# A change to a kernel

A Trainium2 kernel in Tile for eight cores. Each change is traced through the code before it is run; then its result is given, and at the end why.

## The inputs

From the reference program:

~~~python
kernel_name = 'mk_adaln_d1_jaxref_r4_faec64'
~~~

The reference program's inputs, by name, type and shape, before any split over the cores:

~~~text
L0_attn_x: bfloat16 [4, 1024, 1024]
L0_attn_wq_w: bfloat16 [1024, 1024]
L0_attn_wq_b: bfloat16 [1024]
L0_attn_wk_w: bfloat16 [1024, 256]
L0_attn_wk_b: bfloat16 [256]
L0_attn_wv_w: bfloat16 [1024, 256]
L0_attn_wv_b: bfloat16 [256]
L0_attn_wo_w: bfloat16 [1024, 1024]
L0_attn_wo_b: bfloat16 [1024]
L0_ffn_router_w: bfloat16 [4, 1024]
L0_ffn_A: bfloat16 [4, 16, 1024]
L0_ffn_B: bfloat16 [4, 1024, 16]
L0_c: bfloat16 [4, 1024]
L0_wmod: bfloat16 [1024, 6144]
~~~

## The kernel

This version passes the check below. Lines that stand in the diff are not repeated here, as marked.

~~~python
import contextlib
import math
import numpy as np
# ... lines 4 to 9 stand in the diff
ALU = mybir.AluOpType
AF = mybir.ActivationFunctionType
# ... lines 12 to 23 stand in the diff
    wq, wk, wv, wo = (ins["L0_attn_w%s_w" % k] for k in "qkvo")
    bq, bk, bv, bo = (ins["L0_attn_w%s_b" % k] for k in "qkvo")
# ... lines 26 to 45 stand in the diff
        ident = cst.tile([128, 128], F16, name="ident")
# ... lines 47 to 91 stand in the diff
        nc.vector.tensor_scalar_add(sil[:], sil[:], 1.0)
        nc.vector.reciprocal(sil[:], sil[:])
        silh = cst.tile([32, 128], F16, name="silh")
        nc.vector.tensor_mul(silh[:], sil[:], csb[:])
        tp = psM.tile([128, 32], F16, tag="m", name="tp")
        nc.tensor.transpose(tp[:], silh[:], ident[0:32, 0:32])
# ... lines 98 to 116 stand in the diff
        )
# ... lines 118 to 129 stand in the diff
            nc.vector.bn_stats(st[:, 1], src[:, 512:1024])
            mv = wrk.tile([128, 2], F32, name="mv", tag="mv")
            nc.vector.bn_aggr(mv[:], st[:].rearrange("p a b -> p (a b)"))
            lnv = wrk.tile([128, 1], F32, name="lnv", tag="lnv")
            nc.scalar.activation(lnv[:], mv[:, 1:2], AF.Ln, bias=epsv[:])
# ... lines 135 to 303 stand in the diff
            s = {}
            def o_transpose():
                ps = psM.tile([128, 8, 128], F16, tag="m", name="otp")
                for c in range(8):
                    nc.tensor.transpose(ps[:, c], osb[:, t, c * 128 : (c + 1) * 128], ident[:])
                s["oT"] = wrk.tile([128, 8, 128], F16, name="oT", tag="oT")
                nc.vector.tensor_copy(s["oT"][:], ps[:])
                s["x1"] = wrk.tile([128, 1024], F32, name="x1", tag="x1")
            def proj(nh):
                ps = psM.tile([128, 512], F32, tag="m", name="wops")
                for c in range(8):
                    nc.tensor.matmul(ps[:], s["oT"][:, c], wog[:, c, nh * 512 : (nh + 1) * 512], start=(c == 0), stop=(c == 7))
                nc.vector.tensor_add(s["x1"][:, nh * 512 : (nh + 1) * 512], ps[:], xb[:, t, nh * 512 : (nh + 1) * 512])
            def ln2():
                s["xh"] = wrk.tile([128, 1024], F16, name="xh2", tag="xh2")
                layernorm(s["x1"][:], s["xh"][:])
            def h_transpose():
                ps = psM.tile([128, 8, 128], F16, tag="m", name="htp")
                for c in range(8):
                    nc.tensor.transpose(ps[:, c], s["xh"][:, c * 128 : (c + 1) * 128], ident[:])
                s["hT"] = wrk.tile([128, 8, 128], F16, name="hT2", tag="hT2")
                nc.vector.tensor_copy(s["hT"][:], ps[:])
            def mid():
                ps = psM.tile([128, 68], F32, tag="m", name="mips")
                for c in range(8):
                    nc.tensor.matmul(ps[:], s["hT"][:, c], ARM[:, c], start=(c == 0), stop=(c == 7))
                ml = wrk.tile([128, 72], F32, name="ml", tag="ml")
                nc.vector.memset(ml[:, 68:72], -3.0e38)
                nc.vector.tensor_add(ml[:, 0:68], ps[:], abias[:])
                top = wrk.tile([128, 8], F32, name="top", tag="top")
                nc.vector.max(top[:], ml[:, 64:72])
                nm = wrk.tile([128, 1], F32, name="nm", tag="nm")
                nc.vector.tensor_scalar_mul(nm[:], top[:, 0:1], -1.0)
                ex = wrk.tile([128, 4], F32, name="ex", tag="ex")
                nc.scalar.activation(ex[:], ml[:, 64:68], AF.Exp, bias=nm[:])
                gt = wrk.tile([128, 4, 1], F32, name="gt", tag="gt")
                gs = wrk.tile([128, 1], F32, name="gs", tag="gs")
                nc.vector.scalar_tensor_tensor(
                    gt[:].rearrange("p e o -> p (e o)"), ml[:, 64:68], top[:, 1:2], ex[:], ALU.is_ge, ALU.mult, accum_out=gs[:]
                )
                nc.vector.reciprocal(gs[:], gs[:])
                mg = wrk.tile([128, 4, 16], F16, name="mg", tag="mg")
                nc.vector.scalar_tensor_tensor(
                    mg[:], ml[:, 0:64].rearrange("p (e r) -> p e r", r=16), gs[:], gt[:].to_broadcast([128, 4, 16]), ALU.mult, ALU.mult
                )
                ps2 = psM.tile([64, 128], F16, tag="m", name="mgps")
                nc.tensor.transpose(ps2[:], mg[:].rearrange("p e r -> p (e r)"), ident[:])
                s["mg"] = wrk.tile([64, 128], F16, name="mgT", tag="mgT")
                nc.vector.tensor_copy(s["mg"][:], ps2[:])
            def delta(nh):
                ps = psM.tile([128, 512], F32, tag="m", name="dps")
# ... lines 355 to 380 stand in the diff
~~~

## The check

Each version is built for the chip and then run in the instruction-level simulator with its race detector on. The run must end, and the outputs must be finite and agree with the reference within bounds. A version can fail by a data race, a semaphore race, a deadlock, NaN or inf, wrong values, a read of memory that it has not written, or a refusal by the build. The simulator fills memory that was never written with NaN and refuses most reads of bytes that still belong to an earlier tile. Tile gives a tile its slot at its first write; tiles of one tag take their slots in the order in which the code first writes them, while other ready work may be reordered; a deadlock over slots is found when the kernel is built.

## Change 1, to the kernel above

~~~diff
--- before.py
+++ after.py
@@ -4,6 +4,7 @@
 import concourse.bass as bass
 import concourse.tile as tile
 from concourse import mybir
+from concourse.libnrt import PhysicalAddress, get_dma_mask_from_physical, logical_to_physical_core_id
 F32 = mybir.dt.float32
 F16 = mybir.dt.float16
 BF16 = mybir.dt.bfloat16
@@ -12,12 +13,19 @@
 AX = mybir.AxisListType
 PSUM = bass.MemoryType.PSUM
 EXP_SHIFT = -72.0
-CHUNKS = [(0, 256), (256, 256)]
+CHUNKS = [(0, 256), (256, 128), (384, 128)]
+ENGINES_SAME, ENGINES_CROSS = 16, 8
 def input_shard_spec():
     return {
-        "L0_attn_x": (("core_a", "core_b"), None, None),
+        "L0_attn_x": (("core_a", "core_b"), "hbm", None),
         "L0_wmod": (None, ("core_a", "core_b", "hbm")),
     }
+def _peer(arm, rank):
+    phys = logical_to_physical_core_id(arm.logical - arm.logical % 8 + rank, arm.node_id_4)
+    me = int(arm) % 128
+    pa = PhysicalAddress.from_phys(phys, node_id=arm.node_id_4)
+    mask = get_dma_mask_from_physical(me, phys)
+    return {"pid": pa.pnc, "routing_id": pa.rid, "dma_engine_mask": mask}, bin(mask).count("1")
 def kernel(tc, ins, outs):
     nc = tc.nc
     x, wmod, cin = ins["L0_attn_x"], ins["L0_wmod"], ins["L0_c"]
@@ -26,20 +34,50 @@
     router, A, B = ins["L0_ffn_router_w"], ins["L0_ffn_A"], ins["L0_ffn_B"]
     out = outs[0][:, :, :].rearrange("b s d -> (b s) d")
     groups = [list(range(8))]
+    pool_only = [mybir.EngineType.Pool]
     pid = nc.partition_id()
-    half = pid % 2
     batch = pid // 2
     with (
         tc.sbuf_pool(name="cst", bufs=1) as cst,
         tc.sbuf_pool(name="wrk", bufs=2) as wrk,
-        tc.sbuf_pool(name="ppool", bufs=6) as ppool,
+        tc.sbuf_pool(name="ppool", bufs=10) as ppool,
         tc.tile_pool(name="psS", bufs=3, space=PSUM) as psS,
         tc.tile_pool(name="psO", bufs=1, space=PSUM) as psO,
         tc.tile_pool(name="psM", bufs=1, space=PSUM) as psM,
+        tc.tile_pool(name="dram", bufs=1, space=bass.MemoryType.DRAM) as dram,
         contextlib.ExitStack() as stack,
     ):
         early_cm = tc.sbuf_pool(name="early", bufs=1)
         early = early_cm.__enter__()
+        csb = cst.tile([32, 128], BF16, name="csb")
+        nc.sync.dma_start(csb[:], cin[:, :].rearrange("b (c p) -> (b c) p", p=128))
+        wm = early.tile([128, 8, 768], BF16, name="wm")
+        wmv = wmod[:, :].rearrange("(c p) n -> p c n", p=128)
+        for k in range(4):
+            nc.sync.dma_start(wm[:, 2 * k : 2 * k + 2], wmv[:, 2 * k : 2 * k + 2])
+        xs = cst.tile([128, 4, 1024], BF16, name="xs")
+        xrows = x[0].rearrange("(t p) d -> p t d", p=128)
+        for t in range(4):
+            nc.sync.dma_start(xs[:, t], xrows[:, t])
+        wks = cst.tile([128, 8, 256], BF16, name="wks")
+        nc.sync.dma_start(wks[:], wk[:, :].rearrange("(c p) n -> p c n", p=128))
+        wqs = cst.tile([128, 8, 1024], BF16, name="wqs")
+        wqv = wq[:, :].rearrange("(c p) n -> p c n", p=128)
+        nc.sync.dma_start(wqs[:, :, 0:512], wqv[:, :, 0:512])
+        wvs = cst.tile([128, 8, 256], BF16, name="wvs")
+        nc.sync.dma_start(wvs[:], wv[:, :].rearrange("(c p) n -> p c n", p=128))
+        nc.sync.dma_start(wqs[:, :, 512:1024], wqv[:, :, 512:1024])
+        wos = cst.tile([128, 8, 1024], BF16, name="wos")
+        wov = wo[:, :].rearrange("(cc j f d) n -> j d cc f n", cc=2, j=4, f=4)
+        for j in range(4):
+            for i in range(2):
+                nc.sync.dma_start(wos[32 * j : 32 * j + 32, 4 * i : 4 * i + 4], wov[j, :, i])
+        arows = cst.tile([68, 1024], BF16, name="arows")
+        nc.sync.dma_start(arows[0:64, :], A[:, :, :].rearrange("e r d -> (e r) d"))
+        nc.sync.dma_start(arows[64:68, :], router[:, :])
+        bsb = cst.tile([128, 8, 4, 16], BF16, name="bsb")
+        for e in range(4):
+            nc.sync.dma_start(bsb[:, :, e], B[e].rearrange("(c p) r -> p c r", p=128))
         ident_d = nc.inline_tensor(np.eye(128, dtype=np.float32))
         identf = cst.tile([128, 128], F32, name="identf")
         nc.gpsimd.dma_start(identf[:], ident_d[:])
@@ -47,45 +85,27 @@
         nc.vector.tensor_copy(ident[:], identf[:])
         identb = cst.tile([128, 128], BF16, name="identb")
         nc.vector.tensor_copy(identb[:], identf[:])
+        brow = cst.tile([10, 128], BF16, name="brow")
+        nc.gpsimd.dma_start(
+            brow[0:8, :].rearrange("g (j d) -> g j d", j=4)[0:4], bq[0:512].rearrange("(j f d) -> f j d", j=4, f=4)
+        )
+        nc.gpsimd.dma_start(
+            brow[4:8, :].rearrange("g (j d) -> g j d", j=4), bq[512:1024].rearrange("(j f d) -> f j d", j=4, f=4)
+        )
+        nc.gpsimd.dma_start(brow[8:10, :], bk[:].rearrange("(g p) -> g p", p=128))
+        bvb = cst.tile([128, 256], BF16, name="bvb")
+        nc.gpsimd.dma_start(bvb[:], bv[:].unsqueeze(0).to_broadcast([128, 256]))
+        bob = cst.tile([128, 1024], BF16, name="bob")
+        nc.gpsimd.dma_start(bob[:], bo[:].unsqueeze(0).to_broadcast([128, 1024]))
         shift = cst.tile([128, 1], F32, name="shift")
         nc.vector.memset(shift[:], EXP_SHIFT)
         epsv = cst.tile([128, 1], F32, name="epsv")
         nc.vector.memset(epsv[:], 1e-5)
-        csb = cst.tile([32, 128], BF16, name="csb")
-        nc.sync.dma_start(csb[:], cin[:, :].rearrange("b (c p) -> (b c) p", p=128))
-        wm = early.tile([128, 8, 768], BF16, name="wm")
-        wmv = wmod[:, :].rearrange("(c p) n -> p c n", p=128)
-        nc.sync.dma_start(wm[:, 0:4], wmv[:, 0:4])
-        nc.sync.dma_start(wm[:, 4:8], wmv[:, 4:8])
-        xs = cst.tile([128, 8, 1024], BF16, name="xs")
-        xrows = x[0]
-        own = xrows[bass.ds(half * 512, 512), :].rearrange("(t p) d -> p t d", p=128)
-        oth = xrows[bass.ds(512 - half * 512, 512), :].rearrange("(t p) d -> p t d", p=128)
-        for t in range(4):
-            nc.sync.dma_start(xs[:, t], own[:, t])
-        for t in range(4):
-            nc.sync.dma_start(xs[:, 4 + t], oth[:, t])
-        wks = early.tile([128, 8, 256], BF16, name="wks")
-        nc.scalar.dma_start(wks[:], wk[:, :].rearrange("(c p) n -> p c n", p=128))
-        wvs = early.tile([128, 8, 256], BF16, name="wvs")
-        nc.scalar.dma_start(wvs[:], wv[:, :].rearrange("(c p) n -> p c n", p=128))
-        wqs = early.tile([128, 8, 1024], BF16, name="wqs")
-        nc.scalar.dma_start(wqs[:], wq[:, :].rearrange("(c p) n -> p c n", p=128))
-        brow = cst.tile([10, 128], BF16, name="brow")
-        nc.sync.dma_start(brow[0:8, :], bq[:].rearrange("(g p) -> g p", p=128))
-        nc.sync.dma_start(brow[8:10, :], bk[:].rearrange("(g p) -> g p", p=128))
-        bvb = cst.tile([128, 256], BF16, name="bvb")
-        nc.gpsimd.dma_start(bvb[:], bv[:].unsqueeze(0).to_broadcast([128, 256]))
-        bob = early.tile([128, 1024], BF16, name="bob")
-        nc.gpsimd.dma_start(bob[:], bo[:].unsqueeze(0).to_broadcast([128, 1024]))
-        wos = cst.tile([128, 8, 1024], BF16, name="wos")
-        nc.sync.dma_start(wos[:], wo[:, :].rearrange("(c p) n -> p c n", p=128))
-        arows = early.tile([68, 1024], BF16, name="arows")
-        nc.sync.dma_start(arows[0:64, :], A[:, :, :].rearrange("e r d -> (e r) d"))
-        nc.sync.dma_start(arows[64:68, :], router[:, :])
-        bsb = early.tile([128, 8, 4, 16], BF16, name="bsb")
-        for e in range(4):
-            nc.sync.dma_start(bsb[:, :, e], B[e].rearrange("(c p) r -> p c r", p=128))
+        mall = cst.tile([128, 8, 24], F32, name="mall")
+        KT = [cst.tile([128, 2, 512], F16, name="KT%d" % k) for k in range(2)]
+        V = [[cst.tile([128, 4, 4, 33], F16, name="V%d%d" % (k, i)) for i in range(2)] for k in range(2)]
+        land = dram.tile([3, 8, 128, 1024], BF16, name="land")
+        last = cst.tile([128, 8, 1024], BF16, name="last")
         sil = cst.tile([32, 128], F32, name="sil")
         nc.vector.tensor_scalar(sil[:], csb[:], -80.0, -1.0, ALU.max, ALU.mult)
         nc.scalar.activation(sil[:], sil[:], AF.Exp)
@@ -98,19 +118,21 @@
         silT = cst.tile([128, 4, 8], F16, name="silT")
         nc.vector.tensor_copy(silT[:].rearrange("p b c -> p (b c)"), tp[:])
         mps = psM.tile([128, 6, 4], F32, tag="m", name="mps")
-        for j in range(6):
-            for c in range(8):
+        for c in range(8):
+            for j in range(6):
                 nc.tensor.matmul(
                     mps[:, j, :], wm[:, c, j * 128 : (j + 1) * 128], silT[:, :, c],
-                    start=(c == 0), stop=(c == 7),
+                    start=(c == 0 and j == 0), stop=(c == 7 and j == 5),
                 )
         mloc = cst.tile([128, 24], F32, name="mloc")
         nc.vector.tensor_copy(mloc[:], mps[:].rearrange("p j b -> p (j b)"))
-        mall = cst.tile([128, 8, 24], F32, name="mall")
-        with tc.collective(replica_groups=groups, shared_outs=[mall[:]], sems=1) as cc:
-            (recv,) = cc.sems
-            inc = cc.remote_dma_broadcast_einops(mall[:], mloc[:], remote_sem=recv, repeat="R p f -> S p R f")
-            cc.wait_inc(recv, inc, acquire=[mall[:]])
+        cc = stack.enter_context(tc.collective(
+            replica_groups=groups, sems=9,
+            shared_outs=[mall[:], KT[1][:], V[1][0][:], V[1][1][:], land[:], last[:]],
+        ))
+        s_mod, s_k, s_v, s_y = cc.sems[0], cc.sems[1:3], cc.sems[3:5], cc.sems[5:9]
+        inc = cc.remote_dma_broadcast_einops(mall[:], mloc[:], remote_sem=s_mod, repeat="R p f -> S p R f")
+        cc.wait_inc(s_mod, inc, acquire=[mall[:]])
         mod = cst.tile([128, 48], F32, name="mod")
         nc.vector.tensor_copy(
             mod[:], mall[:].rearrange("p r (j b) -> p (r j) b", b=4)[:, :, bass.ds(batch, 1)].rearrange("p n b -> p (n b)")
@@ -118,12 +140,6 @@
         sa, ca, ga, sb, cb, gb = (mod[:, 8 * v : 8 * v + 8] for v in range(6))
         nc.vector.tensor_scalar_add(ca, ca, 1.0)
         nc.vector.tensor_scalar_add(cb, cb, 1.0)
-        sgn = cst.tile([128, 8], F32, name="sgn")
-        for g_ in (ga, gb):
-            nc.vector.tensor_scalar(sgn[:], g_, 0.0, 2.0, ALU.is_ge, ALU.mult)
-            nc.vector.tensor_scalar_add(sgn[:], sgn[:], -1.0)
-            nc.vector.tensor_mul(g_, g_, sgn[:])
-            nc.vector.scalar_tensor_tensor(g_, g_, 0.25, sgn[:], ALU.max, ALU.mult)
         def layernorm(src, dst):
             st = wrk.tile([128, 2, 6], F32, name="st", tag="st")
             nc.vector.bn_stats(st[:, 0], src[:, 0:512])
@@ -135,169 +151,208 @@
             rstd = wrk.tile([128, 1], F32, name="rstd", tag="rstd")
             nc.scalar.activation(rstd[:], lnv[:], AF.Exp, scale=-0.5)
             nc.vector.tensor_scalar(dst, src, mv[:, 0:1], rstd[:], ALU.subtract, ALU.mult)
-        hT = early.tile([128, 8, 1024], F16, name="hT")
-        for hf in range(2):
-            xh = wrk.tile([128, 4, 1024], F16, name="xh", tag="xh")
-            for t in range(4):
-                layernorm(xs[:, hf * 4 + t], xh[:, t])
-            for cp in range(4):
-                tps = psS.tile([128, 2, 512], F16, tag="s", name="tps")
-                for c2 in range(2):
-                    c = cp * 2 + c2
-                    for t in range(4):
-                        nc.tensor.transpose(tps[:, c2, t * 128 : (t + 1) * 128], xh[:, t, c * 128 : (c + 1) * 128], ident[:])
-                for c2 in range(2):
-                    c = cp * 2 + c2
-                    dst = hT[:, c, hf * 512 : (hf + 1) * 512]
-                    if c2 == 0:
-                        nc.vector.tensor_scalar(dst, tps[:, c2], ca[:, c : c + 1], sa[:, c : c + 1], ALU.mult, ALU.add)
-                    else:
-                        nc.scalar.activation(dst, tps[:, c2], AF.Identity, bias=sa[:, c : c + 1], scale=ca[:, c : c + 1])
+        hT = cst.tile([128, 8, 512], F16, name="hT")
+        xh = early.tile([128, 4, 1024], F16, name="xh")
+        for t in range(4):
+            layernorm(xs[:, t], xh[:, t])
+        for cp in range(4):
+            tps = psS.tile([128, 2, 512], F16, tag="s", name="tps")
+            for c2 in range(2):
+                c = cp * 2 + c2
+                for t in range(4):
+                    nc.tensor.transpose(tps[:, c2, t * 128 : (t + 1) * 128], xh[:, t, c * 128 : (c + 1) * 128], ident[:])
+            for c2 in range(2):
+                c = cp * 2 + c2
+                if c2 == 0:
+                    nc.vector.tensor_scalar(hT[:, c], tps[:, c2], ca[:, c : c + 1], sa[:, c : c + 1], ALU.mult, ALU.add)
+                else:
+                    nc.scalar.activation(hT[:, c], tps[:, c2], AF.Identity, bias=sa[:, c : c + 1], scale=ca[:, c : c + 1])
         bps = psM.tile([128, 10], BF16, tag="m", name="bps")
         nc.tensor.transpose(bps[:], brow[:], identb[0:10, 0:10])
         bcol = cst.tile([128, 10], F32, name="bcol")
         nc.vector.tensor_copy(bcol[:], bps[:])
-        KT = early.tile([128, 2, 1024], F16, name="KT")
-        KR = cst.tile([128, 8, 1024], F16, name="KR")
-        for cc_ in range(2):
-            for hf in range(2):
-                ps = psS.tile([128, 512], F32, tag="s", name="kps")
-                for c in range(8):
-                    nc.tensor.matmul(
-                        ps[:], wks[:, c, cc_ * 128 : (cc_ + 1) * 128], hT[:, c, hf * 512 : (hf + 1) * 512],
-                        start=(c == 0), stop=(c == 7),
-                    )
-                nc.vector.tensor_scalar_add(KT[:, cc_, hf * 512 : (hf + 1) * 512], ps[:], bcol[:, 8 + cc_ : 9 + cc_])
-            for j in range(4):
-                for f in range(4):
-                    nc.sync.dma_start(KR[32 * f : 32 * f + 32, cc_ * 4 + j, :], KT[32 * j : 32 * j + 32, cc_, :])
-        V = cst.tile([128, 8, 8, 33], F16, name="V")
-        nc.gpsimd.memset(V[:, :, :, 32:33], 1.0)
-        for rt in range(8):
-            ps = psS.tile([128, 8, 32], F32, tag="s", name="vps")
-            for c in range(8):
-                nc.tensor.matmul(
-                    ps[:].rearrange("p g d -> p (g d)"), hT[:, c, rt * 128 : (rt + 1) * 128], wvs[:, c, :],
-                    start=(c == 0), stop=(c == 7),
-                )
-            nc.vector.tensor_add(V[:, rt, :, 0:32], ps[:], bvb[:].rearrange("p (g d) -> p g d", d=32))
+        for k in range(2):
+            for i in range(2):
+                nc.gpsimd.memset(V[k][i][:, :, :, 32:33], 1.0)
         QT = cst.tile([128, 8, 512], F16, name="QT")
-        for g in range(8):
-            ps = psS.tile([128, 512], F32, tag="s", name="qps")
-            for c in range(8):
-                nc.tensor.matmul(
-                    ps[:], wqs[:, c, g * 128 : (g + 1) * 128], hT[:, c, 0:512],
-                    start=(c == 0), stop=(c == 7),
-                )
-            nc.vector.tensor_scalar_add(QT[:, g, :], ps[:], bcol[:, g : g + 1])
+        wqg = wqs[:].rearrange("p c (i j f d) -> p c i f j d", i=2, j=4, f=4)
+        wqp = cst.tile([128, 8, 8, 128], BF16, name="wqp")
+        def k_proj(i, pool, tag):
+            st = {}
+            def part(a):
+                if a == 0:
+                    st["ps"] = pool.tile([128, 512], F32, tag=tag, name="kps")
+                for c in range(4 * a, 4 * a + 4):
+                    nc.tensor.matmul(st["ps"][:], wks[:, c, i * 128 : (i + 1) * 128], hT[:, c], start=(c == 0), stop=(c == 7))
+                if a == 1:
+                    nc.vector.tensor_scalar_add(KT[0][:, i], st["ps"][:], bcol[:, 8 + i : 9 + i])
+            return [lambda: part(0), lambda: part(1), lambda: send_pair(KT[1][:, i], KT[0][:, i], s_k[i])]
+        def q_proj(g, pool, tag):
+            st = {}
+            def part(a):
+                if a == 0:
+                    nc.vector.tensor_copy(wqp[:, g].rearrange("p c (j d) -> p c j d", d=32), wqg[:, :, g // 4, g % 4])
+                    st["ps"] = pool.tile([128, 512], F32, tag=tag, name="qps")
+                for c in range(4 * a, 4 * a + 4):
+                    nc.tensor.matmul(st["ps"][:], wqp[:, g, c], hT[:, c], start=(c == 0), stop=(c == 7))
+                if a == 1:
+                    nc.vector.tensor_scalar_add(QT[:, g], st["ps"][:], bcol[:, g : g + 1])
+            return [lambda: part(0), lambda: part(1)]
+        def v_proj(i, pool, tag):
+            st = {}
+            def part(a):
+                if a == 0:
+                    st["ps"] = pool.tile([128, 4, 4, 32], F32, tag=tag, name="vps")
+                for t in range(2 * a, 2 * a + 2):
+                    for c in range(8):
+                        nc.tensor.matmul(
+                            st["ps"][:, t].rearrange("p j d -> p (j d)"), hT[:, c, t * 128 : (t + 1) * 128], wvs[:, c, i * 128 : (i + 1) * 128],
+                            start=(c == 0), stop=(c == 7),
+                        )
+                if a == 1:
+                    for t in range(4):
+                        nc.vector.tensor_add(
+                            V[0][i][:, t, :, 0:32], st["ps"][:, t], bvb[:, i * 128 : (i + 1) * 128].rearrange("p (j d) -> p j d", d=32)
+                        )
+            return [lambda: part(0), lambda: part(1), lambda: send_pair(V[1][i][:], V[0][i][:], s_v[i])]
+        def send_pair(dst, src, sem):
+            for arm in tc.SwitchCoreId(pool_only):
+                to, n = _peer(arm, (arm.logical % 8) ^ 1)
+                assert n == ENGINES_SAME
+                cc.remote_dma(dst, src, remote_sem=sem, **to)
+            cc.wait_inc(sem, ENGINES_SAME, acquire=[dst])
+        for step in k_proj(0, psS, "s") + q_proj(0, psS, "s") + v_proj(0, psS, "s"):
+            step()
+        wog = wos[:].bitcast(F16)
+        gabc = cst.tile([128, 1024], F32, name="gabc")
+        gw = cst.tile([128, 1024], F32, name="gw")
+        xb = cst.tile([128, 4, 1024], F32, name="xb")
+        ART = cst.tile([128, 8, 68], F16, name="ART")
+        ARM = cst.tile([128, 8, 68], F16, name="ARM")
+        abias = cst.tile([128, 68], F32, name="abias")
+        bg = cst.tile([128, 8, 64], F16, name="bg")
+        BG = cst.tile([64, 1024], F16, name="BG")
         gah = cst.tile([128, 8], F16, name="gah")
-        nc.vector.tensor_copy(gah[:], ga)
         sbh = cst.tile([128, 8], F16, name="sbh")
-        nc.vector.tensor_copy(sbh[:], sb)
-        gabc = cst.tile([128, 1024], F32, name="gabc")
-        for hf in range(2):
+        def gates():
+            sgn = cst.tile([128, 8], F32, name="sgn")
+            for g_ in (ga, gb):
+                nc.vector.tensor_scalar(sgn[:], g_, 0.0, 2.0, ALU.is_ge, ALU.mult)
+                nc.vector.tensor_scalar_add(sgn[:], sgn[:], -1.0)
+                nc.vector.tensor_mul(g_, g_, sgn[:])
+                nc.vector.scalar_tensor_tensor(g_, g_, 0.25, sgn[:], ALU.max, ALU.mult)
+            nc.vector.tensor_copy(gah[:], ga)
+            nc.vector.tensor_copy(sbh[:], sb)
+        def gate_rows(hf):
             ps = psM.tile([128, 512], F32, tag="m", name="gps")
             for k in range(4):
                 c = hf * 4 + k
                 nc.tensor.matmul(ps[:, k * 128 : (k + 1) * 128], gah[:, c : c + 1].to_broadcast([128, 128]), ident[:], start=True, stop=True)
             nc.vector.tensor_copy(gabc[:, hf * 512 : (hf + 1) * 512], ps[:])
-        wog = wos[:].bitcast(F16)
-        for c in range(8):
+        def gate_wo(c):
             nc.gpsimd.tensor_mul(wog[:, c], wos[:, c], gabc[:])
-        gw = cst.tile([128, 1024], F32, name="gw")
-        nc.gpsimd.tensor_mul(gw[:], bob[:], gabc[:])
-        ART = cst.tile([128, 8, 68], F16, name="ART")
-        ARM = cst.tile([128, 8, 68], F16, name="ARM")
-        for hf in range(2):
+        def a_rows(hf):
             ps = psM.tile([128, 4, 68], BF16, tag="m", name="aps")
             for k in range(4):
                 c = hf * 4 + k
                 nc.tensor.transpose(ps[:, k], arows[:, c * 128 : (c + 1) * 128], identb[0:68, 0:68])
             nc.vector.tensor_copy(ART[:, hf * 4 : hf * 4 + 4], ps[:])
-        for c in range(8):
-            nc.vector.tensor_scalar_mul(ARM[:, c], ART[:, c], cb[:, c : c + 1])
-        ps = psM.tile([128, 68], F32, tag="m", name="abps")
-        for c in range(8):
-            nc.tensor.matmul(ps[:], sbh[:, c : c + 1].to_broadcast([128, 128]), ART[:, c], start=(c == 0), stop=(c == 7))
-        abias = cst.tile([128, 68], F32, name="abias")
-        nc.vector.tensor_copy(abias[:], ps[:])
-        bg = early.tile([128, 8, 64], F16, name="bg")
-        for c in range(8):
-            nc.vector.tensor_scalar(bg[:, c], bsb[:, c].rearrange("p e r -> p (e r)"), gb[:, c : c + 1], 4.0, ALU.mult, ALU.mult)
-        ps = psM.tile([64, 8, 128], F16, tag="m", name="bgps")
-        for c in range(8):
-            nc.tensor.transpose(ps[:, c], bg[:, c], ident[:])
-        BG = cst.tile([64, 1024], F16, name="BG")
-        nc.vector.tensor_copy(BG[:], ps[:].rearrange("p c q -> p (c q)"))
+            for k in range(4):
+                c = hf * 4 + k
+                nc.vector.tensor_scalar_mul(ARM[:, c], ART[:, c], cb[:, c : c + 1])
+        def a_bias():
+            ps = psM.tile([128, 68], F32, tag="m", name="abps")
+            for c in range(8):
+                nc.tensor.matmul(ps[:], sbh[:, c : c + 1].to_broadcast([128, 128]), ART[:, c], start=(c == 0), stop=(c == 7))
+            nc.vector.tensor_copy(abias[:], ps[:])
+        def b_gate():
+            for c in range(8):
+                nc.vector.tensor_scalar(bg[:, c], bsb[:, c].rearrange("p e r -> p (e r)"), gb[:, c : c + 1], 4.0, ALU.mult, ALU.mult)
+        def b_rows():
+            ps = psM.tile([64, 8, 128], F16, tag="m", name="bgps")
+            for c in range(8):
+                nc.tensor.transpose(ps[:, c], bg[:, c], ident[:])
+            nc.vector.tensor_copy(BG[:], ps[:].rearrange("p c q -> p (c q)"))
+        def x_bias(t):
+            if t == 0:
+                nc.gpsimd.tensor_mul(gw[:], bob[:], gabc[:])
+            nc.gpsimd.tensor_add(xb[:, t], xs[:, t], gw[:])
         early_cm.__exit__(None, None, None)
         late = stack.enter_context(tc.sbuf_pool(name="late", bufs=1, reuse_waits="tile"))
         scale = 1.0 / math.sqrt(32.0)
         osb = late.tile([128, 4, 1024], F16, name="osb")
         ysb = late.tile([128, 4, 1024], BF16, name="ysb")
-        xb = late.tile([128, 4, 1024], F32, name="xb")
-        for t in range(4):
-            nc.gpsimd.tensor_add(xb[:, t], xs[:, t], gw[:])
-        def attention(q0, nq, steps):
+        def attention(q0, nq, steps, own_first):
             nqt, kpu = nq // 128, 512 // nq
-            units = [(g, kg, hp) for g in range(8) for kg in range(8 // kpu) for hp in range(2)]
+            per_g = 8 // kpu
+            pairs = [(g, kg) for g in range(8) for kg in range(per_g)]
+            if own_first:
+                h = per_g // 2
+                own = [(g, kg) for g in range(2) for kg in range(h)]
+                peer = [(g, kg) for g in range(2) for kg in range(h, per_g)]
+                score_order = own + peer + pairs[2 * per_g :]
+            else:
+                score_order = list(pairs)
+            pv_order = list(pairs)
             ptiles = {}
             otile = {}
-            def scores(u):
-                g, kg, hp = units[u]
+            done = set()
+            def scores(pr, hp):
+                g, kg = pr
                 sp = psS.tile([128, 2, kpu, nq], F32, tag="s", name="sp")
                 for kk in range(kpu):
-                    for f2 in range(2):
-                        f = hp * 2 + f2
+                    for j2 in range(2):
+                        j = hp * 2 + j2
                         kt = kg * kpu + kk
                         nc.tensor.matmul(
-                            sp[:, f2, kk, :],
-                            KR[32 * f : 32 * f + 32, g, kt * 128 : (kt + 1) * 128],
-                            QT[32 * f : 32 * f + 32, g, q0 : q0 + nq],
+                            sp[:, j2, kk, :],
+                            KT[kt // 4][32 * j : 32 * j + 32, g // 4, kt % 4 * 128 : (kt % 4 + 1) * 128],
+                            QT[32 * j : 32 * j + 32, g, q0 : q0 + nq],
                             start=True, stop=True,
                         )
-                return sp
-            def softexp(u, sp):
                 pt = ppool.tile([128, 2, kpu, nq], BF16, tag="p", name="pt")
                 nc.scalar.activation(pt[:], sp[:], AF.Exp, bias=shift[:], scale=scale)
-                ptiles[u] = pt
-            def pv(u):
-                g, kg, hp = units[u]
-                pt = ptiles.pop(u)
-                first = kg == 0 and hp == 0
-                last = kg == 8 // kpu - 1 and hp == 1
-                if first:
+                ptiles[pr, hp] = pt
+            def pv(pr):
+                g, kg = pr
+                if kg == 0:
                     otile[g] = psO.tile([128, nqt, 4, 33], F32, tag="o", name="ot")
                 ot = otile[g]
-                for kk in range(kpu):
-                    kt = kg * kpu + kk
-                    for f2 in range(2):
-                        f = hp * 2 + f2
-                        for t in range(nqt):
-                            nc.tensor.matmul(
-                                ot[:, t, f, :], pt[:, f2, kk, t * 128 : (t + 1) * 128], V[:, kt, g, :],
-                                start=(first and kk == 0 and f2 == 0 and t == 0),
-                                stop=(last and kk == kpu - 1 and f2 == 1 and t == nqt - 1),
-                            )
-                if last:
+                for hp in range(2):
+                    pt = ptiles.pop((pr, hp))
+                    for kk in range(kpu):
+                        kt = kg * kpu + kk
+                        for j2 in range(2):
+                            j = hp * 2 + j2
+                            for t in range(nqt):
+                                nc.tensor.matmul(
+                                    ot[:, t, j, :], pt[:, j2, kk, t * 128 : (t + 1) * 128], V[kt // 4][g // 4][:, kt % 4, j, :],
+                                    start=(kg == 0 and hp == 0 and kk == 0 and j2 == 0 and t == 0),
+                                    stop=(kg == per_g - 1 and hp == 1 and kk == kpu - 1 and j2 == 1 and t == nqt - 1),
+                                )
+                if kg == per_g - 1:
                     rl = wrk.tile([128, nqt, 4, 1], F32, name="rl", tag="rl")
                     nc.vector.reciprocal(rl[:], ot[:, :, :, 32:33])
                     t0 = q0 // 128
-                    for t in range(nqt):
-                        nc.vector.tensor_mul(
-                            osb[:, t0 + t, g * 128 : (g + 1) * 128].rearrange("p (f d) -> p f d", d=32),
-                            ot[:, t, :, 0:32], rl[:, t].to_broadcast([128, 4, 32]),
-                        )
-            n = len(units)
-            per = (n // 2 + 1 + len(steps) - 1) // max(len(steps), 1)
-            for p in range(n // 2 + 1):
-                if p < n // 2:
-                    for u in (2 * p, 2 * p + 1):
-                        softexp(u, scores(u))
-                if p > 0:
-                    pv(2 * p - 2)
-                    pv(2 * p - 1)
-                if steps and p % max(per, 1) == 0:
+                    nc.vector.tensor_mul(
+                        osb[:, t0 : t0 + nqt, g * 128 : (g + 1) * 128].rearrange("p t (j d) -> p t j d", d=32),
+                        ot[:, :, :, 0:32], rl[:].to_broadcast([128, nqt, 4, 32]),
+                    )
+            budget = 0.0
+            rate = len(steps) / (len(pairs) - 1)
+            for n, pr in enumerate(score_order):
+                scores(pr, 0)
+                scores(pr, 1)
+                for _ in range(2):
+                    if pv_order and pv_order[0] in done:
+                        pv(pv_order.pop(0))
+                done.add(pr)
+                budget += max(rate, 1.0)
+                while steps and budget >= 1.0:
                     steps.pop(0)()
+                    budget -= 1.0
+            while pv_order:
+                pv(pv_order.pop(0))
             while steps:
                 steps.pop(0)()
         def tail_steps(t):
@@ -355,26 +410,36 @@
                 nc.tensor.matmul(ps[:], s["mg"][:], BG[:, nh * 512 : (nh + 1) * 512], start=True, stop=True)
                 nc.vector.tensor_add(ysb[:, t, nh * 512 : (nh + 1) * 512], ps[:], s["x1"][:, nh * 512 : (nh + 1) * 512])
             return [o_transpose, lambda: proj(0), lambda: proj(1), ln2, h_transpose, mid, lambda: delta(0), lambda: delta(1)]
-        def send_step(q0, nq):
+        def send_step(t):
             def go():
-                t0, nt = q0 // 128, nq // 128
-                yall = late.tile([128, 8, nt, 1024], BF16, name="yall", tag="yall")
-                with tc.collective(replica_groups=groups, shared_outs=[yall[:]], sems=1) as cc:
-                    (recv,) = cc.sems
-                    n = 0
-                    for t in range(t0, t0 + nt):
-                        n += cc.remote_dma_broadcast_einops(yall[:, :, t - t0, :], ysb[:, t, :], remote_sem=recv, repeat="R p f -> S p R f")
-                    cc.wait_inc(recv, n, acquire=[yall[:]])
-                for t in range(t0, t0 + nt):
-                    nc.sync.dma_start(
-                        out.rearrange("(r t p) d -> t p r d", t=4, p=128)[t], yall[:, :, t - t0, :]
-                    )
+                dst = (lambda r: land[t, r]) if t < 3 else (lambda r: last[:, r])
+                whole = land[t] if t < 3 else last[:]
+                total = 3 * ENGINES_SAME + 4 * ENGINES_CROSS
+                for arm in tc.SwitchCoreId(pool_only):
+                    rank = arm.logical % 8
+                    if rank == 0:
+                        cc.wait_inc(s_y[t], total, acquire=[whole])
+                    else:
+                        to, n = _peer(arm, 0)
+                        assert n == (ENGINES_SAME if rank < 4 else ENGINES_CROSS)
+                        cc.remote_dma(dst(rank), ysb[:, t], remote_sem=s_y[t], **to)
+                with tc.If(pid == 0):
+                    ov = out.rearrange("(r t p) d -> t r p d", t=4, p=128)[t]
+                    nc.sync.dma_start(ov[0], ysb[:, t])
+                    for r in range(1, 8):
+                        nc.sync.dma_start(ov[r], dst(r))
             return go
-        steps = []
+        steps = k_proj(1, psM, "m")
+        steps = q_proj(1, psM, "m") + q_proj(2, psM, "m") + steps + v_proj(1, psM, "m")
+        for g in range(3, 8):
+            steps += q_proj(g, psM, "m")
+        steps += [gates, lambda: gate_rows(0), lambda: gate_rows(1)]
+        steps += [lambda c=c: gate_wo(c) for c in range(8)]
+        steps += [lambda: a_rows(0), lambda: a_rows(1), a_bias, b_gate, b_rows]
+        steps += [lambda t=t: x_bias(t) for t in range(4)]
         for q0, nq in CHUNKS:
-            attention(q0, nq, steps)
+            attention(q0, nq, steps, q0 == 0)
             for t in range(q0 // 128, (q0 + nq) // 128):
-                steps += tail_steps(t)
-            steps.append(send_step(q0, nq))
+                steps += tail_steps(t) + [send_step(t)]
         while steps:
             steps.pop(0)()
~~~

### Trace

1. The hunks, in diff order:
 - Imports; `CHUNKS` becomes (0,256), (256,128), (384,128); `x` is sharded by rows too; `_peer` is new.
 - `ppool` goes from 6 to 10 buffers; a DRAM pool is added; loads move to the front; `wos` and `brow` are loaded permuted; `early` keeps only `wm` and `xh`.
 - New buffers: `KT`, `V`, `land`, `last`.
 - `mps` swaps its loops and start flags.
 - One collective with nine semaphores replaces two kinds of collective.
 - Layer norm covers 512 rows. K and V are projected for own rows, and the pair exchanges them (`s_k`, `s_v`).
 - Attention has separate score and PV orders, tag "p".
 - Output rows go to core 0 through `s_y`, and only core 0 writes `out`.

2. `mps`: `start=(c == 0 and j == 0)`. The tile is 96 bytes in one bank. At c=0, j=0 the bank's bits are cleared; j=1..5 find clear bits in their columns and overwrite; c=1..7 add. The PSUM page of the Trainium skill names this idiom: the first flag only on the first matmul issued in the bank, with disjoint columns. The old order (j outside) had one start per j; the new order needs exactly one. Closed.

3. Head permutation. `wqg` splits the columns as (i j f d) and takes i=g//4, f=g%4, so `QT[:, g]` holds partitions (j d) for head 16i+4j+f, whose KV head is 4i+j. Scores use `KT[kt // 4][32 * j : ..., g // 4]`, which is column block i*128+32j, KV head 4i+j. PV uses `V[kt // 4][g // 4][:, kt % 4, j, :]`, the same head. `brow` rows 0-3 come from `bq[0:512]` as f by (j d), and rows 4-7 from the second half. `wos[32j.., 4i+f]` comes from rows (i j f d), which matches `osb` columns g*128+32j+d after the transpose. All agree.

4. Are `QT` and `KT` written before they are read? The step list is q1(2), q2(2), k1(3), v1(3), q3..q7(10), gates and rows(3), `gate_wo`(8), rows and bias(5), `x_bias`(4): 40 steps over 32 pairs, rate 40/31 = 1.29.
 - The score order is (0,0),(0,1),(1,0),(1,1),(0,2),(0,3),(1,2),(1,3),(2,0)...
 - Before n=2, floor(2.58)=2 steps have run, so q1 is complete for (1,0).
 - Before n=8, 10 steps have run, so q2, k1 and v1 are done. Before n=12, 15 have run, and q3 ends at 12.
 - At n=16 (g=4), 20 have run, so q7 is done too. `KT[1][:, 0]` is acquired before attention begins.
 Each writer precedes its reader.

5. Slots of "p". At n=1 `pv((0,0))` runs; at n=2 `pv((0,1))`; at n=3 and n=4 none, since (0,2) is not in `done`. At n=5 tiles 11 and 12 are written with four pairs live, 8 tiles of 10; taken in order, they need the slots of (0,0), already consumed. At n=6, `pv((0,3))` and `pv((1,0))` run; n=7 can take slots already consumed. No cycle. `psO` has one slot, and PV goes g by g in `pairs` order. On `psM`, part 0 and part 1 of each projection are consecutive steps, and no other step takes "m" between them. Banks: 3×2 + 1 + 1 = 8.

6. Score matmuls of row tiles j and j+1 write `sp[:, j2]`. Each j2 spans 512 fp32, a bank of its own, for kpu=2, nq=256 and for kpu=4, nq=128 alike. The two row tiles of one `sp` tile stay in separate banks. In `v_proj` each t finishes its c loop before the next start clears bits, so nothing accumulates further on completed sums.

7. SBUF per partition, padded to 32 bytes. `cst`: the loads, identities and biases through `epsv` 56384; `mall`, `KT`, `V`, `last` bring 81856; through `bcol` 91232; `QT` 99424; `wqp` 115808; `gabc`, `gw` 124000; `xb` 140384; `ART` through `sgn` 146016. `wrk` is 2×11264 = 22528. `ppool` is 10×2048 = 20480. `early` is 12288+8192 = 20480, and `late` is 16384 in its place. The peak is 209504 against about 208 KiB. It fits by about 3,300 bytes over the printed tiles.

8. Lifetimes at `early_cm.__exit__`. Do later steps read tiles of `early`? `hT`, `wks`, `wqs`, `wvs`, `arows`, `bsb`, `bob` and `bg` are all in `cst` now. Only `wm` and `xh` go, and their readers are traced earlier.

9. Exchange semaphores. `s_k[i]` and `s_v[i]` each receive one transfer of 16 and have one wait for 16. `s_y[t]` receives 3×16 + 4×8 = 80, waited once on rank 0; the asserts tie each mask to its constant. No semaphore is reused. Deadlock: both cores of a pair send before waiting, in the same order. Core 0's Pool queue blocks on `s_y[0]` only after its K and V sends, and no other core waits on core 0 after that.

10. V ones column: `nc.gpsimd.memset(V[k][i][:, :, :, 32:33], 1.0)` also writes `V[1]`, a shared output, after the collective is entered. Can the peer's V land at the same time? The peer sends V after its own `cc.wait_inc(s_k[0], ...)`. The wait inside the pool-only rank 0 arm suggests that such waits run on Pool. That increment comes from this core's K send, which stands after the memsets in Pool code. So a chain exists: memset, K send, peer's wait, peer's V send. Its weak link is the first: issue order on Pool is not completion, and the K send needs only DVE's `KT[0]` write. The memsets have no inputs and can run during the projections, far ahead. The bytes written are 1.0 from both sides, so the ones column holds either way. Whether the detector accepts the link is not printed; this stays a possible race.

11. Output. `land[t, r]` or `last[:, r]` is acquired by core 0 and read in `tc.If(pid == 0)`; row 0 comes from local `ysb`. `(r t p)` matches batch=pid//2 and half=pid%2 with the "hbm" sharding. Other cores no longer write `out`; that the check takes core 0's copy is not shown. Key order within a softmax does not matter with the constant `EXP_SHIFT`.

12. Weighing. Layout, step order, slots, banks, space and counts close. Open are the memset of `V[1]` (possible race) and `out` on cores 1-7. The riskiest access is the peer's write of `V[1][0]`, ordered behind the memset by `cc.wait_inc(sem, ENGINES_SAME, acquire=[dst])` of the K exchange. The forecast is a pass, with a data race as the main alternative.

Verdict before the run: it passes the check (chance of passing: 60 in 100).

### Result

The version failed with a data race.

~~~text
concourse.bass_interp.WorkerRaceCondition: Worker process crashed during simulation: 1 (exit code 1), 2 (exit code 1), 3 (exit code 1), 4 (exit code 1), 5 (exit code 1), 6 (exit code 1), 7 (exit code 1), 8 (exit code 1)
Worker 1 raised bass_rust.RaceCondition: Multi-core race on V10_184: prior op issued by core 0, current op issued by core 1 (detected on core 0)
WRITE(V10_184) without proper synchronization with prior op WRITE(V10_184) which is core 0 Pool instruction #13, but this WRITE is only synchronized with core 0 Pool instructions through #4.
Prior Instruction I-351 :  PL Memset wait:S[DMAHOSTGEN0_88]>=16 out=[dt.float16@V10_184_set+32:[[528, 128], [33, 16]]] mode=Const constant=15360  update:S[Pool_88]++1 layer=timed_kernel
Current Instruction I-933 :  PL RemoteDMAHostgenTriggerAnt wait:S[monotonic_255]>=R[Pool_monotonic_255_cnt] out=[dt.float16@V10_184_set:[[528, 128], [1, 528]]] in=[dt.float16@V00_182_set:[[528, 128], [1, 528]]] local_sem_update=SyncUpdate(sync_type='semaphore', id=133, ant_name='DMAHOSTGEN3_88', update_mode='sem-add-imm', update_value=16, update_reg=None) dma_engine_masks=[65535] alu_ops=[0] n_srcs=[1] n_dsts=[1] dst_core_ids=[4] dst_routing_ids=[0] dst_write_sems=[104] dst_write_sem_names=['collective_3_88'] src_core_ids=[256] src_read_sems=[256] src_read_sem_names=['']  layer=timed_kernel
Prior Instruction Traceback:
File "kernel.py", line 176, in kernel
nc.gpsimd.memset(V[k][i][:, :, :, 32:33], 1.0)
Current Instruction Traceback:
File "kernel.py", line 225, in kernel
step()
File "kernel.py", line 217, in <lambda>
return [lambda: part(0), lambda: part(1), lambda: send_pair(V[1][i][:], V[0][i][:], s_v[i])]
File "kernel.py", line 222, in send_pair
~~~

## Trying a fix

Step 10 found this race: the message's `V10_184` is `V[1][0]`, core 0's Pool #13 is the memset, and core 1's send is ordered only through #4. That send also carries `V[0][0]`'s ones column, so the receiver's memset is needless; `V[1][1]` has the same slip.

~~~diff
--- before.py
+++ after.py
@@ -172,7 +172,6 @@
         bcol = cst.tile([128, 10], F32, name="bcol")
         nc.vector.tensor_copy(bcol[:], bps[:])
-        for k in range(2):
-            for i in range(2):
-                nc.gpsimd.memset(V[k][i][:, :, :, 32:33], 1.0)
+        for i in range(2):
+            nc.gpsimd.memset(V[0][i][:, :, :, 32:33], 1.0)
         QT = cst.tile([128, 8, 512], F16, name="QT")
         wqg = wqs[:].rearrange("p c (i j f d) -> p c i f j d", i=2, j=4, f=4)
~~~

Neither `V[1]` tile keeps a local writer after the collective is entered. The sends cover all 33 columns, and PV reads wait through `acquire=[dst]`; the local memsets of `V[0]` still precede the sends that read them. `KT[1]`, `land` and `last` already have no local writer. Counts and space stay the same. The remaining risk is a later fault in the output path or in the values, which the early stop hid. Chance of passing: 77 in 100.

The patched version passed the check.

The run confirms that the four memsets included two needless writers: with `V[0][i]` alone set, the check ends without a race and PV reads no unwritten column. It was not run on a chip. The patch cures the fault and adds no order or wait; the pair exchange and its overlap stay. The hunk also drops the memset of `V[1][1]`, which no run tested alone. The printed lines show no other place to mend.

## Why change 1 failed

The deciding rule is a settled fact about the tools: by default `cc.wait_inc` executes nothing; it holds this core's later accesses of its `acquire=` buffers, and no engine by itself. The peer's send of `V[0][0]` touches neither of its K buffers and stands before the first score that reads `KT[1]`, so it does not wait for this core's K to arrive. Before the change `V` was a private tile that no peer wrote, so its memset needed no order across cores.

Both writers store 1.0 in those bytes, whichever lands last (not run on a chip).

The trace in hindsight. Step 10 found the exact pair but went wrong on what orders it. It assumed that "The peer sends V after its own `cc.wait_inc(s_k[0], ...)`" and inferred from the rank 0 arm that such waits run on Pool. Here the `wait_inc` holds later accesses of its `acquire` buffer, `KT[1][:, i]`. The `V[0][0]` send reads `V[0][0]`, writes the peer's `V[1][0]` and stands before the first score that reads `KT[1]`, so it is not held. The weak link was therefore the peer's wait as well, not only the first link that the step blamed.

The printed `acquire=[dst]` names only that buffer, and the memsets stand after the `tc.collective` whose `shared_outs` list `V[1][0][:]` and `V[1][1][:]`. For `V[1][0]` that is a local write of a shared output with nothing after it that the peer's send into that tile waits for, which was enough to forecast a race.

Step 9 has the same error in "Core 0's Pool queue blocks on `s_y[0]`". Step 12 repeats the false ordering. Step 10's remark that the bytes written are 1.0 from both sides stands. The space sum of 209504 bytes and the step counts recount correctly. The patched version passed, so the output on cores 1-7, which step 12 left open, was no fault for this check.

To carry over. When a buffer becomes a `shared_outs` target of a collective opened early, look for local writes of it after the entry, and credit a plain `cc.wait_inc` with holding later accesses of its `acquire=` buffers and what is ordered after those accesses, but not by itself a send that neither touches the buffers nor follows such an access.
